# A change to a kernel

A Trainium2 kernel in raw Bass. Each change is traced through the code before it is run; then its result is given, and at the end why.

## The inputs

From the reference program:

~~~python
kernel_name = 'mk_perceiver_d2_seqx_r8_67aae6'
~~~

The reference program's inputs, by name, type and shape:

~~~text
x: float32 [1, 64, 128]
ctx_1024: float32 [1, 6272, 128]
mask_SxS2_ik0: int32 [64, 6272]
L0_xattn_W_q: float32 [128, 1024]
L0_xattn_W_k: float32 [128, 1024]
L0_xattn_W_v: float32 [128, 1024]
L0_xattn_W_o: float32 [1024, 128]
L0_attn_qkv: float32 [384, 128]
L0_attn_wo: float32 [128, 128]
L0_ffn_router_w: float32 [8, 128]
L0_ffn_gate_w: float32 [8, 512, 128]
L0_ffn_up_w: float32 [8, 512, 128]
L0_ffn_down_w: float32 [8, 128, 512]
L1_xattn_Wq: float32 [128, 1024]
L1_xattn_Wk: float32 [128, 1024]
L1_xattn_Wv: float32 [128, 1024]
L1_xattn_Wo: float32 [1024, 128]
L1_xattn_bo: float32 [128]
L1_attn_Wq: float32 [128, 128]
L1_attn_Wk: float32 [128, 128]
L1_attn_Wv: float32 [128, 128]
L1_attn_Wb: float32 [128, 4]
L1_attn_conv_w_q: float32 [128, 4]
L1_attn_conv_w_k: float32 [128, 4]
L1_attn_conv_w_v: float32 [128, 4]
L1_attn_fir_short_w: float32 [4, 32, 5]
L1_attn_fir_long_w: float32 [4, 32, 64]
L1_attn_mlp_w1: float32 [144, 128]
L1_attn_mlp_b1: float32 [128]
L1_attn_mlp_w2: float32 [128, 4]
L1_attn_mlp_b2: float32 [4]
L1_attn_logit_temp: float32 [1]
L1_attn_conv_res_logit: float32 [4]
L1_attn_rms_w: float32 [32]
L1_attn_Wo: float32 [128, 128]
L1_ffn_W_in: float32 [128, 512]
L1_ffn_b_in: float32 [512]
L1_ffn_W_out: float32 [512, 128]
L1_ffn_b_out: float32 [128]
~~~

## The kernel

This version passes the check below. Parts that the changes do not touch are left out, as marked.

~~~python
from contextlib import ExitStack
import numpy as np
import concourse.bass as bass
from concourse import mybir
P = 128
S = 64
D = 128
H = 16
DK = 64
PAIRS = H // 2
NK = 6272
KT = NK // P
CH = 7
TC = KT // CH
CK = TC * P
HALF = CK // 2
RT = H * S // P
EXPERTS = 8
FF = 512
FT = FF // P
AH, AD = 16, 8
DH, DD = 4, 32
FIR_S, FIR_L, TAPS = 5, 64, 4
SCALE_STEP = (CH - 1) * RT + 3
DOWN_AT = [(6 + e // 4, e % 4 * D) for e in range(EXPERTS - 1)] + [(0, D)]
WARM = [0, 6, 6, 14, 6, 6]
FLOOR = 0.08
MASKED = -1e20
MASK_SLOTS = 5
NEVER = -1e30
LN_EPS = 1e-5
HALF_SCALE = 2.0 ** 15
CTX_SCALE = 2.0 ** 14
ROUND = 12582912.0
ALU = mybir.AluOpType
ACT = mybir.ActivationFunctionType
AX = mybir.AxisListType.X
# ... lines 38 to 43 left out
CONST = {}
# ... lines 45 to 50 left out
CONST_W = _at
PARAM = {}
# ... lines 53 to 58 left out
PARAM_W = _at
def constants():
    t = np.zeros((P, CONST_W), np.float32)
    def put(name, value):
        a, b = CONST[name]
        t[:, a:b] = value
# ... lines 65 to 81 left out
def build(nc, dram):
    with ExitStack() as ctx:
        def sb(name, shape, dt=F32):
            return ctx.enter_context(nc.sbuf_tensor(name, shape, dt))
        sems = {}
        def sem(name):
            if name not in sems:
                sems[name] = ctx.enter_context(nc.semaphore(name))
            return sems[name]
        ps = ctx.enter_context(nc.psum_tensor("ps", [P, 8, 512], F32))
# ... lines 92 to 94 left out
        ctxN = sb("ctxN", [P, KT * D])
        ctxT_hi = sb("ctxT_hi", [P, NK], F32R)
        ctxT_lo = sb("ctxT_lo", [P, NK], F32R)
        maskb = sb("maskb", [P, NK], BF16)
        ctxN_parts = ctxN[:].bitcast(F16)
        scale_diag = maskb[:, 0:2 * D].bitcast(F32)
        scale_rows = maskb[:, 2 * D:4 * D].bitcast(F32)
        scaled = maskb[:, CK:3 * CK].bitcast(F32)
        ch_amax = sb("ch_amax", [P, CH + 1])
        ch_scale = sb("ch_scale", [P, 1])
        ch_back = sb("ch_back", [P, 1])
# ... lines 106 to 112 left out
        downT = moe[:, 2 * EXPERTS * FF:].rearrange("p (f d) -> p f d", d=D)
        ctxT_raw = moe[:, 0:NK]
        mask_raw = moe[:, NK:NK + MASK_SLOTS * CK].bitcast(I32)
        d_w = sb("d_w", [P, 5 * D])
        w1s = sb("w1s", [16, D])
        win = sb("win", [P, FT, D])
        wout = sb("wout", [P, FT, D])
        def C(name, rows=slice(0, P)):
            return cst[rows, CONST[name][0]:CONST[name][1]]
        def W(name, rows=slice(0, P)):
            return par[rows, PARAM[name][0]:PARAM[name][1]]
        ident = C("ident")
        regions = [[moe, EXPERTS * FF, 3 * EXPERTS * FF]]
        def late(rows, *shape):
            n = int(np.prod(shape))
            region = next(g for g in regions if g[2] - g[1] >= n)
            v = region[0][0:rows, region[1]:region[1] + n]
            region[1] += n
            return v.rearrange("p (a b) -> p a b", a=shape[0]) if len(shape) > 1 else v
# ... lines 132 to 138 left out
        GT_lo = sb("GT_lo", [P, RT, P], F32R)
        probs = sb("probs", [P, 2, CK])
        probsT = sb("probsT", [P, 2, CK])
        probsT_parts = probsT[:].rearrange("p b k -> p (b k)").bitcast(F16).rearrange("p (b h k) -> p b h k", b=2, h=2)
        rowmax = sb("rowmax", [P, 2])
        negmax = sb("negmax", [P, (CH + 1) * RT])
        alpha = sb("alpha", [P, CH * RT])
        chunksum = sb("chunksum", [P, CH * RT])
        den = sb("den", [P, RT])
        rden = sb("rden", [P, RT])
        U = sb("U", [P, RT, D])
        GT = U
        UT = sb("UT", [P, RT, P])
        OT = sb("OT", [P, PAIRS, 2, S])
        QT = OT[:, 0:4, :, :].rearrange("p j a s -> p (j a) s")
# ... lines 154 to 161 left out
        PT = probsT[:, 0, 0:4 * P].rearrange("p (j c) -> p j c", j=4)
# ... lines 163 to 192 left out
        R = late(P, S)
        Z = ctxN[:, 0:S * S].rearrange("p (g c) -> p g c", g=8)
# ... lines 195 to 228 left out
        DMAS = {"x": 1, "cst": 1, "par": 1, "in0": 2, "out0": 2, "in1": 2, "out1": 2, "small_attn": 1, "experts": 3,
                "delta": 2, "ffn": 2}
        def loaded(eng, *names):
            for name in names:
                eng.wait_ge(sem("ld_" + name), 16 * DMAS[name])
        @block.sync
        def _(sp):
            def load(name, dst, src):
                sp.dma_start(dst, dram[src]).then_inc(sem("ld_" + name), 16)
            load("x", x[:], "x")
            load("cst", cst[:], "cst")
            for c in range(CH):
                keys, slot = slice(c * CK, (c + 1) * CK), c % MASK_SLOTS
                landed = sem(f"ld_chunk{c}")
                sp.dma_start(ctxT_raw[:, keys], dram["ctxT"][:, keys]).then_inc(landed, 16)
                if c >= MASK_SLOTS:
                    sp.wait_ge(sem("mask_ready"), c - MASK_SLOTS + 1)
                for a in range(2):
                    sp.dma_start(mask_raw[a * S:(a + 1) * S, slot * CK:(slot + 1) * CK],
                                 dram["mask"][:, keys]).then_inc(landed, 16)
                sp.dma_start(ctxN[:, keys], dram["ctxN"][:, keys]).then_inc(landed, 16)
                if c == 0:
                    load("par", par[:], "par")
            for name, t, src in (("out0", wv, "wv0"), ("out0", wo, "wo0"), ("ffn", win, "win"), ("ffn", wout, "wout"),
                                 ("small_attn", a_w, "a_w"), ("delta", d_w, "d_w"), ("delta", w1s, "w1s")):
                load(name, t[:], src)
            sp.wait_ge(sem("ctxT_ready"), CH)
            sp.wait_ge(sem("mask_ready"), CH)
            load("experts", gateT, "gateT")
            load("experts", upT, "upT")
# ... lines 259 to 268 left out
        def flash_pe(pe, L):
            base = L * CH * RT
            scores_ready, exp_done = sem("scores_ready"), sem("exp_done")
            turned = [sem("turned_lo"), sem("turned_hi")]
            copied = [sem("copied_lo"), sem("copied_hi")]
            pv_done, u_added = sem("pv_done"), sem("u_added")
            def scores(c, r):
                n, b, first = c * RT + r, r % 2, isinstance(c, int) and c == 0
                if not (first and r < 2):
                    pe.wait_ge(exp_done if L else sem("masked"), base + n - 1)
                if first and r == RT // 2:
                    pe.wait_ge(sem("g_copied"), 3 * L + 3)
                if r == 0 and L == 0:
                    pe.wait_ge(sem("ctxT_ready"), c + 1)
                for h in range(2):
                    out = ps[:, 2 * b + h, 0:HALF]
                    keys = bass.ds(c * CK + h * HALF, HALF)
                    pe.matmul(out, GT_hi[:, r, :], ctxT_hi[:, keys], start=True, stop=False)
                    pe.matmul(out, GT_hi[:, r, :], ctxT_lo[:, keys], start=False, stop=False)
                    ins = pe.matmul(out, GT_lo[:, r, :], ctxT_hi[:, keys], start=False, stop=True)
                ins.then_inc(scores_ready, 1)
            def turn(c, r):
                n, b, first = c * RT + r, r % 2, isinstance(c, int) and c == 0
                pe.wait_ge(exp_done, base + n + 1)
                for part, tiles in enumerate((range(0, 4), range(4, TC))):
                    if not (first and r == 0):
                        pe.wait_ge(copied[part], base + n)
                    for k in tiles:
                        ins = pe.transpose(ps[:, 4 + part, (k % 4) * P:(k % 4 + 1) * P],
                                           probs[:, b, k * P:(k + 1) * P], ident)
                    ins.then_inc(turned[part], 1)
            def pv(c, r):
                n, b, first = c * RT + r, r % 2, isinstance(c, int) and c == 0
                if L == 1:
                    pe.wait_ge(sem("uppers"), 2 * n + 2)
                    if first and r == 0:
                        pe.wait_ge(sem("ctx_parts"), CH)
                    if not (first and r < 2):
                        pe.wait_ge(u_added, base + n - 1)
                    parts = ctxN_parts[:, bass.ds(2 * c * CK, 2 * CK)]
                    for p_part, c_part in ((0, 0), (0, 1), (1, 0)):
                        if p_part == 1:
                            pe.wait_ge(copied[0], base + n + 1)
                            pe.wait_ge(copied[1], base + n + 1)
                        for k in range(TC):
                            ins = pe.matmul(ps[:, 6 + b, 0:D], probsT_parts[:, b, p_part, k * P:(k + 1) * P],
                                            parts[:, c_part * CK + k * D:c_part * CK + (k + 1) * D],
                                            start=(c_part == 0 and p_part == 0 and k == 0),
                                            stop=(p_part == 1 and k == TC - 1))
                    ins.then_inc(pv_done, 1)
                    return
                pe.wait_ge(copied[0], base + n + 1)
                pe.wait_ge(copied[1], base + n + 1)
                if not (first and r < 2):
                    pe.wait_ge(u_added, base + n - 1)
                if L == 0 and isinstance(n, int) and n == SCALE_STEP:
                    pe.wait_ge(sem("scale_diag"), 1)
                    pe.matmul(ps[:, 6 + b, D:2 * D], C("ones"), scale_diag, start=True, stop=True)
# ... lines 327 to 330 left out
            def chunk(c, last=False):
                for r in range(RT):
                    if r < RT - 2:
                        scores(c, r + 2)
                    elif not last:
                        scores(c + 1, r + 2 - RT)
                    pv(c, r)
                    if r < RT - 1:
                        turn(c, r + 1)
                    elif not last:
                        turn(c + 1, 0)
            scores(0, 0)
            scores(0, 1)
            turn(0, 0)
            chunk(0)
            with pe.Fori(1, CH - 1) as c:
                chunk(c)
            chunk(CH - 1, last=True)
        def flash_act(act, L):
            base = L * CH * RT
            nm_ready, exp_done = sem("negmax_ready"), sem("exp_done")
            turned, copied, pv_done = sem("turned_lo"), sem("copied_lo"), sem("pv_done")
            def exps(c, r):
                n, b, first = c * RT + r, r % 2, isinstance(c, int) and c == 0
                act.wait_ge(nm_ready, base + n + 1)
                new = negmax[:, bass.ds(n + RT, 1)]
                act.activation(alpha[:, bass.ds(n, 1)], negmax[:, bass.ds(n, 1)], ACT.Exp, bias=new, scale=-1.0)
                pr = probs[:, b, :].rearrange("p (h k) -> p h k", h=2)
                if L and not (first and r < 2):
                    act.wait_ge(sem("turned_hi"), base + n - 1)
                act.activation(pr, ps[:, 2 * b:2 * b + 2, 0:HALF] if L else pr, ACT.Exp, bias=new, scale=DK ** -0.5,
                               accum_out=chunksum[:, bass.ds(n, 1)]).then_inc(exp_done, 1)
            def copy_lo(c, r):
                n, b, first = c * RT + r, r % 2, isinstance(c, int) and c == 0
                act.wait_ge(turned, base + n + 1)
                if not (first and r < 2):
                    act.wait_ge(pv_done, base + n - 1)
                if L == 1:
                    act.activation(probsT_parts[:, b, 0, 0:4 * P], ps[:, 4, :], ACT.Copy,
                                   scale=HALF_SCALE).then_inc(sem("uppers"), 1)
                    act.wait_ge(sem("turned_hi"), base + n + 1)
                    act.activation(probsT_parts[:, b, 0, 4 * P:CK], ps[:, 5, 0:(TC - 4) * P], ACT.Copy,
                                   scale=HALF_SCALE).then_inc(sem("uppers"), 1)
                    return
                act.copy(probsT[:, b, 0:4 * P], ps[:, 4, :]).then_inc(copied, 1)
                if L == 0:
                    act.wait_ge(sem("turned_hi"), base + n + 1)
                    act.copy(probsT[:, b, 4 * P:CK], ps[:, 5, 0:(TC - 4) * P]).then_inc(sem("copied_hi"), 1)
            def chunk(c, last=False):
                for r in range(RT):
                    copy_lo(c, r)
                    if r < RT - 1:
                        exps(c, r + 1)
                    elif not last:
                        exps(c + 1, 0)
            exps(0, 0)
            chunk(0)
            with act.Fori(1, CH - 1) as c:
                chunk(c)
            chunk(CH - 1, last=True)
        def flash_dve(dve, L):
            base = L * CH * RT
            scores_ready, nm_ready, rowmax_ready = sem("scores_ready"), sem("negmax_ready"), sem("rowmax")
            copied = [sem("copied_lo"), sem("copied_hi")]
            pv_done, u_added, den_added = sem("pv_done"), sem("u_added"), sem("den_added")
            def maximum(c, r):
                n, b, first = c * RT + r, r % 2, isinstance(c, int) and c == 0
                dve.wait_ge(scores_ready, base + n + 1)
                src = ps[:, 2 * b:2 * b + 2, 0:HALF]
                if L == 0:
                    if r == 0:
                        dve.wait_ge(sem("mask_ready"), c + 1)
                    if not (first and r < 2):
                        dve.wait_ge(sem("turned_hi"), base + n - 1)
                    masked = probs[:, b, :].rearrange("p (h k) -> p h k", h=2)
                    dve.tensor_tensor(masked, src, maskb[:, bass.ds(c * CK, CK)].rearrange("p (h k) -> p h k", h=2),
                                      ALU.add).then_inc(sem("masked"), 1)
                    dve.wait_ge(sem("masked"), base + n + 1)
                    src = masked
                dve.tensor_reduce(rowmax[:, b:b + 1], src, mybir.AxisListType.XY,
                                  ALU.max).then_inc(rowmax_ready, 1)
                dve.wait_ge(rowmax_ready, base + n + 1)
                dve.tensor_scalar(negmax[:, bass.ds(n + RT, 1)], rowmax[:, b:b + 1], -(DK ** -0.5),
                                  negmax[:, bass.ds(n, 1)], ALU.mult, ALU.min).then_inc(nm_ready, 1)
            def add(c, r):
                n, b, first = c * RT + r, r % 2, isinstance(c, int) and c == 0
                dve.wait_ge(sem("exp_done"), base + n + 1)
                if not first:
                    dve.wait_ge(den_added, base + n - RT + 1)
                dve.scalar_tensor_tensor(den[:, r:r + 1], den[:, r:r + 1], alpha[:, bass.ds(n, 1)],
                                         chunksum[:, bass.ds(n, 1)], ALU.mult, ALU.add).then_inc(den_added, 1)
                dve.wait_ge(pv_done, base + n + 1)
                if L == 0 and isinstance(n, int) and n == SCALE_STEP:
                    dve.tensor_copy(scale_rows, ps[:, 6 + b, D:2 * D]).then_inc(sem("scale_rows"), 1)
                if not first:
                    dve.wait_ge(u_added, base + n - RT + 1)
                dve.scalar_tensor_tensor(U[:, r, :], U[:, r, :], alpha[:, bass.ds(n, 1)],
                                         ps[:, 6 + b, 0:D], ALU.mult, ALU.add).then_inc(u_added, 1)
            def scale(r):
                dve.wait_ge(den_added, base + (CH - 1) * RT + r + 1)
                dve.reciprocal(rden[:, r:r + 1], den[:, r:r + 1]).then_inc(sem("den_inverted"), 1)
                dve.wait_ge(u_added, base + (CH - 1) * RT + r + 1)
                dve.wait_ge(sem("den_inverted"), L * RT + r + 1)
                dve.tensor_scalar(U[:, r, :], U[:, r, :], rden[:, r:r + 1], None, ALU.mult).then_inc(
                    sem("u_scaled"), 1)
            def lowers(c, r):
                n, b = c * RT + r, r % 2
                for part, (a, w) in enumerate(((0, 4 * P), (4 * P, CK - 4 * P))):
                    dve.wait_ge(sem("uppers"), 2 * n + part + 1)
                    dve.scalar_tensor_tensor(probsT_parts[:, b, 1, a:a + w], ps[:, 4 + part, 0:w], HALF_SCALE,
                                             probsT_parts[:, b, 0, a:a + w], ALU.mult,
                                             ALU.subtract).then_inc(copied[part], 1)
            def chunk(c, first=False, last=False):
                for r in range(RT):
                    if r < RT - 1:
                        maximum(c, r + 1)
                    elif not last:
                        maximum(c + 1, 0)
                    if r > 0:
                        add(c, r - 1)
                    elif not first:
                        add(c - 1, RT - 1)
                    if L == 1:
                        lowers(c, r)
                    elif r == 1 and not last:
                        channel_max(c + 1)
                    elif r == 0 and last:
                        channel_scales()
                    if last and r > 0:
                        scale(r - 1)
            def channel_max(c):
                dve.wait_ge(sem("ctxT_ready"), c + 1)
                dve.tensor_reduce(ch_amax[:, bass.ds(c, 1)], ctxT_hi[:, bass.ds(c * CK, CK)].bitcast(F32), AX,
                                  ALU.max, apply_absolute_value=True).then_inc(sem("ch_max"), 1)
            def channel_scales():
                whole = ch_amax[:, CH:CH + 1]
                steps = iter(range(CH + 1, CH + 6))
                dve.wait_ge(sem("ch_max"), CH)
                dve.tensor_reduce(whole, ch_amax[:, 0:CH], AX, ALU.max).then_inc(sem("ch_max"), 1)
                dve.wait_ge(sem("ch_max"), next(steps))
                dve.tensor_scalar(whole, whole, 1e-20, None, ALU.max).then_inc(sem("ch_max"), 1)
                dve.wait_ge(sem("ch_max"), next(steps))
                dve.tensor_scalar(whole.bitcast(I32), whole.bitcast(I32), 0x7F800000, None,
                                  ALU.bitwise_and).then_inc(sem("ch_max"), 1)
                dve.wait_ge(sem("ch_max"), next(steps))
                dve.reciprocal(ch_scale[:], whole).then_inc(sem("ch_max"), 1)
                dve.tensor_scalar(ch_back[:], whole, 1.0 / (CTX_SCALE * HALF_SCALE), None,
                                  ALU.mult).then_inc(sem("ch_back"), 1)
                dve.wait_ge(sem("ch_max"), next(steps))
                dve.tensor_scalar(ch_scale[:], ch_scale[:], CTX_SCALE, None, ALU.mult).then_inc(sem("ch_scale"), 1)
            if L == 0:
                channel_max(0)
            maximum(0, 0)
            chunk(0, first=True)
            with dve.Fori(1, CH - 1) as c:
                chunk(c)
            chunk(CH - 1, last=True)
            add(CH - 1, RT - 1)
            scale(RT - 1)
        def norm_dve(dve, seq, i):
            seq(dve.bn_stats(stats6[:], x[:]))
            seq(dve.bn_aggr(mv[:], stats6[:]))
            dve.tensor_scalar(veps[:], mv[:, 1:2], LN_EPS, None, ALU.add).then_inc(sem("ln_var"), 1)
            dve.wait_ge(sem("ln_rstd"), i + 1)
            dve.tensor_scalar(xn[:], x[:], mv[:, 0:1], rstd[:], ALU.subtract, ALU.mult).then_inc(sem("ln_xn"), 1)
            dve.wait_ge(sem("ln_turned"), i + 1)
            dve.tensor_copy(xnT[:], ps[:, 7, 0:P]).then_inc(sem("ln_xnT"), 1)
            dve.wait_ge(sem("ln_xnT"), i + 1)
        def norm_pool(pool, i):
            pool.wait_ge(sem("ln_var"), i + 1)
            pool.tensor_tensor(rstd[:], veps[:], C("power"), ALU.pow).then_inc(sem("ln_rstd"), 1)
        def stay_warm(pe, bank, k):
            for _ in range(k):
                pe.matmul(ps[:, bank, 0:P], ident, ident, start=True, stop=True)
        def norm_pe(pe, i):
            if i:
                stay_warm(pe, 2, WARM[i])
            pe.wait_ge(sem("ln_xn"), i + 1)
            pe.transpose(ps[:, 7, 0:P], xn[:], ident).then_inc(sem("ln_turned"), 1)
            stay_warm(pe, 2, 2)
        def fold_q_pe(pe, L, i, src):
            for j in range(PAIRS):
                ins = pe.matmul(ps[:, 0, j * S:(j + 1) * S], wq[:, j * P:(j + 1) * P], src[:, 0:S],
                                start=True, stop=True)
            ins.then_inc(sem("q_ready"), 1)
            stay_warm(pe, 6, 5)
            pe.wait_ge(sem("q_copied"), i + 1)
            for j in range(PAIRS):
                for par_ in range(2):
                    rows = slice(par_ * DK, (par_ + 1) * DK)
                    ins = pe.matmul(ps[:, 4 + par_, j * S:(j + 1) * S], wkT[rows, j, :], QT[rows, j, :],
                                    start=True, stop=True)
            ins.then_inc(sem("g_ready"), 1)
        def fold_q_dve(dve, seq, i):
            dve.wait_ge(sem("q_ready"), i + 1)
            dve.tensor_copy(QT.rearrange("p j s -> p (j s)"), ps[:, 0, :]).then_inc(sem("q_copied"), 1)
            dve.wait_ge(sem("g_ready"), i + 1)
            if i == 2:
                dve.tensor_copy(GT[:, 0:4, :].rearrange("p r c -> p (r c)"), ps[:, 4, :]).then_inc(
                    sem("g_copied"), 1)
                return
            seq(dve.tensor_copy(GT_hi[:, 0:4, :].rearrange("p r c -> p (r c)"), ps[:, 4, :]))
            for half in range(2):
                if half == 1:
                    dve.wait_ge(sem("g_copied"), 3 * i + 2)
                hi = GT_hi[:, 4 * half:4 * half + 4, :].rearrange("p r c -> p (r c)").bitcast(F32)
                dve.tensor_tensor(GT_lo[:, 4 * half:4 * half + 4, :].rearrange("p r c -> p (r c)"),
                                  ps[:, 4 + half, :], hi, ALU.subtract).then_inc(sem("g_copied"), 1)
        def fold_q_act(act, i):
            act.wait_ge(sem("g_ready"), i + 1)
            act.copy((GT if i == 2 else GT_hi)[:, 4:8, :].rearrange("p r c -> p (r c)"), ps[:, 5, :]).then_inc(
                sem("g_copied"), 1)
        def project_pe(pe, L, i):
            pe.wait_ge(sem("ut_copied"), 2 * i + 2)
            for j in range(PAIRS):
                for par_ in range(2):
                    h, g = 2 * j + par_, par_ * PAIRS + j
                    ins = pe.matmul(ps[par_ * DK:(par_ + 1) * DK, 2, j * S:(j + 1) * S],
                                    wv[:, h * DK:(h + 1) * DK], UT[:, g // 2, (g % 2) * S:(g % 2 + 1) * S],
                                    start=True, stop=True)
            ins.then_inc(sem("o_ready"), 1)
            for j in range(PAIRS):
                if j % (PAIRS // 2) == 0:
                    pe.wait_ge(sem("o_copied"), 2 * i + 1 + j // (PAIRS // 2))
                ins = pe.matmul(ps[:, 3, 0:D], OT[:, j, :, :].rearrange("p a s -> p (a s)"), wo[:, j, :],
                                start=(j == 0), stop=(j == PAIRS - 1))
            ins.then_inc(sem("y_ready"), 1)
        def project_dve(dve, i):
            dve.wait_ge(sem("o_ready"), i + 1)
            for part in range(2):
                js = slice(part * PAIRS // 2, (part + 1) * PAIRS // 2)
                dve.tensor_copy(OT[:, js, :, :], ps[:, 2, :].rearrange("p (j s) -> p j s", j=PAIRS)[:, js, :]
                                .unsqueeze(2).broadcast_to([P, PAIRS // 2, 2, S])).then_inc(sem("o_copied"), 1)
            dve.wait_ge(sem("y_ready"), i + 1)
        def turn_u_pe(pe, L):
            for r in range(RT):
                pe.wait_ge(sem("u_scaled"), L * RT + r + 1)
                ins = pe.transpose(ps[:, r // 4, (r % 4) * P:(r % 4 + 1) * P], U[:, r, :], ident)
                if r % 4 == 3:
                    ins.then_inc(sem("u_turned"), 1)
        def turn_u_dve(dve, seq, L):
            dve.wait_ge(sem("u_turned"), 2 * L + 1)
            ut, src = UT[:, 0:4, :].rearrange("p r c -> p (r c)"), ps[:, 0, :]
            if L == 1:
                dve.tensor_scalar(ut, src, ch_back[:], None, ALU.mult).then_inc(sem("ut_copied"), 1)
            else:
                dve.tensor_copy(ut, src).then_inc(sem("ut_copied"), 1)
        def turn_u_act(act, L):
            act.wait_ge(sem("u_turned"), 2 * L + 2)
            ut, src = UT[:, 4:8, :].rearrange("p r c -> p (r c)"), ps[:, 1, :]
            if L == 1:
                act.activation(ut, src, ACT.Copy, scale=ch_back[:]).then_inc(sem("ut_copied"), 1)
            else:
                act.copy(ut, src).then_inc(sem("ut_copied"), 1)
        @block.tensor
        def _(pe):
            pe.wait_ge(sem("cleared"), 2)
            for _ in range(12):
                pe.matmul(ps[:, 6, 0:P], U[:, 0, :], U[:, 0, :], start=True, stop=True)
            loaded(pe, "cst", "in0")
            norm_pe(pe, 0)
            pe.wait_ge(sem("ln_xnT"), 1)
            fold_q_pe(pe, 0, 0, xnT)
            stay_warm(pe, 6, 8)
            pe.wait_ge(sem("g_copied"), 2)
            flash_pe(pe, 0)
            turn_u_pe(pe, 0)
            loaded(pe, "out0")
            project_pe(pe, 0, 0)
            norm_pe(pe, 1)
            pe.wait_ge(sem("ln_xnT"), 2)
            loaded(pe, "small_attn")
            pe.matmul(ps[:, 0, 0:2 * D], xnT[:], a_w[:, 0:2 * D], start=True, stop=True)
            pe.matmul(ps[:, 1, 0:D], xnT[:], a_w[:, 2 * D:3 * D], start=True, stop=True).then_inc(sem("a_qkv"), 1)
            stay_warm(pe, 6, 6)
            pe.wait_ge(sem("a_rotated"), 1)
            pe.transpose(ps[:, 2, 0:P], qk[:, 0:D], ident)
            pe.transpose(ps[:, 2, P:2 * P], qk[:, D:2 * D], ident).then_inc(sem("a_turned"), 1)
            stay_warm(pe, 6, 6)
            pe.wait_ge(sem("a_kexp"), 1)
            for hh in range(2):
                ins = pe.matmul(ps[hh * S:(hh + 1) * S, 3, :], aqT[:, hh * S:(hh + 1) * S],
                                kexp[:, 8 * hh:8 * hh + 8, :], start=True, stop=True)
            ins.then_inc(sem("a_scores"), 1)
            stay_warm(pe, 6, 18)
            pe.wait_ge(sem("a_probs"), 1)
            for j in range(4):
# ... lines 618 to 636 left out
            def gate_up(e):
                b = e % 2
                if e >= 2:
                    pe.wait_ge(sem("m_h"), e - 1)
                for w, bank in ((gateT, 2 + b), (upT, 4 + b)):
                    for f in range(FT):
                        ins = pe.matmul(ps[:, bank, f * S:(f + 1) * S], w[:, (e * FT + f) * P:(e * FT + f + 1) * P],
                                        xnT[:, 0:S], start=True, stop=True)
                    ins.then_inc(sem("m_gate" if bank < 4 else "m_up"), 1)
            def down(e):
                pe.wait_ge(sem("m_h"), e + 1)
                for f in range(FT):
                    ins = pe.matmul(ps[:, DOWN_AT[e][0], DOWN_AT[e][1]:DOWN_AT[e][1] + D],
                                    hT[:, e % 2, f, :, :].rearrange("p a s -> p (a s)"), downT[:, e * FT + f, :],
                                    start=(f == 0), stop=(f == FT - 1))
                ins.then_inc(sem("m_down"), 1)
# ... lines 653 to 687 left out
            pe.wait_ge(sem("b_probs"), 1)
            pe.wait_ge(sem("f_wcopied"), 1)
            for j in range(4):
                ins = pe.transpose(ps[:, 4, j * P:(j + 1) * P], sm[:, 2 * j:2 * j + 2, :].rearrange("p a t -> p (a t)"),
                                   ident)
            ins.then_inc(sem("b_pturned"), 1)
            pe.wait_ge(sem("b_pcopied"), 1)
            for jj in range(2):
                rows = slice(jj * S, (jj + 1) * S)
                pe.matmul(ps[:, jj, :], xn[rows, :], PT[rows, :, :].rearrange("p j c -> p (j c)"), start=True,
                          stop=True).then_inc(sem("b_u"), 1)
            project_pe(pe, 1, 2)
            norm_pe(pe, 4)
            pe.wait_ge(sem("ln_xnT"), 5)
            loaded(pe, "delta")
            for i in range(3):
                ins = pe.matmul(ps[:, 0, i * S:(i + 1) * S], d_w[:, i * D:(i + 1) * D], xnT[:, 0:S],
                                start=True, stop=True)
            ins.then_inc(sem("d_qkv"), 1)
            pe.matmul(ps[:, 1, 0:S], W("wb"), xnT[:, 0:S], start=True, stop=True).then_inc(sem("d_beta"), 1)
            pe.wait_ge(sem("d_sq"), 1)
            pe.matmul(ps[:, 2, 0:2 * S], C("block32"), sq, start=True, stop=True).then_inc(sem("d_norm"), 1)
            for g in range(8):
                pe.wait_ge(sem("d_z"), g + 1)
                w = S - 8 * g
                pe.matmul(ps[:, g, 0:8 * w], C("block32"), Z[:, g, 0:8 * w], start=True,
                          stop=True).then_inc(sem("d_a"), 1)
            pe.wait_ge(sem("d_subst"), S - 1)
            pe.matmul(ps[0:S, 0, 0:DH * S], qkh[:, 1, :], qexp.rearrange("p h t -> p (h t)"), start=True,
                      stop=True).then_inc(sem("d_b"), 1)
            pe.transpose(ps[0:S, 1, 0:D], R, ident).then_inc(sem("d_uturned"), 1)
            pe.wait_ge(sem("d_fir"), 1)
            for i, src in ((0, loc[:, 0, :]), (1, loc[:, 1, :]), (3, vpad[:, FIR_L - 1:])):
                ins = pe.transpose(ps[0:S, 2, i * D:(i + 1) * D], src, ident)
            pe.wait_ge(sem("d_bcopied"), 1)
            pe.wait_ge(sem("d_ucopied"), 1)
            for h in range(DH):
                ins = pe.matmul(ps[0:S, 2, 2 * D + h * DD:2 * D + (h + 1) * DD], Bm[:, h, :],
                                u_s[:, h * DD:(h + 1) * DD], start=True, stop=True)
            ins.then_inc(sem("d_branches"), 1)
            pe.wait_ge(sem("d_stats"), 1)
            for h in range(DH):
                ins = pe.transpose(ps[0:16, 3, h * S:(h + 1) * S], st[:, h, :, :].rearrange("p a b -> p (a b)"),
                                   C("ident", slice(0, S))[:, 0:S])
            ins.then_inc(sem("d_sturned"), 1)
            pe.matmul(ps[:, 4, 0:DH * S], d_w[:, 4 * D:5 * D], xnT[:, 0:S].unsqueeze(1).broadcast_to([P, DH, S]),
                      start=True, stop=False)
            pe.wait_ge(sem("d_scopied"), 1)
            pe.matmul(ps[:, 4, 0:DH * S], w1s[:], statsT.rearrange("p h t -> p (h t)"), start=False,
                      stop=True).then_inc(sem("d_hidden"), 1)
            pe.wait_ge(sem("d_gelu"), 1)
            for h in range(DH):
                ins = pe.matmul(ps[0:S, 5, 4 * h:4 * h + 4], hg[:, h, :], W("w2"), start=True, stop=True)
            ins.then_inc(sem("d_gate"), 1)
            pe.wait_ge(sem("d_mixed"), 1)
            pe.transpose(ps[:, 6, 0:S], om, C("ident", slice(0, S))[:, 0:S]).then_inc(sem("d_mturned"), 1)
            pe.wait_ge(sem("d_mcopied"), 1)
            pe.matmul(ps[:, 5, 128:256], oT[:].rearrange("p a s -> p (a s)"), d_w[:, 3 * D:4 * D],
                      start=True, stop=True).then_inc(sem("d_y"), 1)
            norm_pe(pe, 5)
            for i in range(2):
                pe.wait_ge(sem("f_amx"), i + 1)
                pe.transpose(ps[0:1, 1, 0:P], amx[:], ident).then_inc(sem("f_amxT"), 1)
                pe.wait_ge(sem("f_amxr"), i + 1)
                pe.matmul(ps[:, 2, 0:1], C("ones", slice(0, 1)), amxr[:], start=True,
                          stop=True).then_inc(sem("f_amxb"), 1)
                if i == 0:
                    pe.wait_ge(sem("f_xq"), 1)
                    for f in range(FT):
                        ins = pe.matmul(ps[:, 3, f * S:(f + 1) * S], winq[:, f, :], xq[:, 0:S], start=True, stop=True)
                    ins.then_inc(sem("f_hidden"), 1)
            pe.wait_ge(sem("f_hq"), 1)
            for f in range(FT):
                ins = pe.matmul(ps[0:S, 4, 0:D], hid[:, f, :], wqo[:, f, :], start=(f == 0), stop=(f == FT - 1))
            ins.then_inc(sem("f_y"), 1)
        @block.gpsimd
        def _(pool):
            steps = [0]
            def pseq(ins):
                steps[0] += 1
                ins.then_inc(sem("pool_step"), 1)
                pool.wait_ge(sem("pool_step"), steps[0])
            pool.memset(den[:], 0.0).then_inc(sem("cleared"), 1)
            pool.memset(U[:], 0.0).then_inc(sem("cleared"), 1)
            pool.memset(negmax[:, 0:RT], 3e38).then_inc(sem("cleared"), 1)
            for i in range(3):
                pool.memset(qkv_pad[i][:, 0:TAPS - 1], 0.0).then_inc(sem("pads"), 1)
            pool.memset(vpad[:, 0:FIR_L - 1], 0.0).then_inc(sem("pads"), 1)
            loaded(pool, "cst")
            norm_pool(pool, 0)
            for c in range(CH):
                keys, slot = slice(c * CK, (c + 1) * CK), c % MASK_SLOTS
                pool.wait_ge(sem(f"ld_chunk{c}"), 4 * 16)
                pool.tensor_copy(ctxT_hi[:, keys], ctxT_raw[:, keys]).then_inc(sem("ctxT_upper"), 1)
                pool.wait_ge(sem("ctxT_upper"), c + 1)
                pool.tensor_tensor(ctxT_lo[:, keys], ctxT_raw[:, keys], ctxT_hi[:, keys].bitcast(F32),
                                   ALU.subtract).then_inc(sem("ctxT_ready"), 1)
                pool.tensor_scalar(maskb[:, keys], mask_raw[:, slot * CK:(slot + 1) * CK], 0.0, MASKED,
                                   ALU.is_equal, ALU.mult).then_inc(sem("mask_ready"), 1)
            pool.wait_ge(sem("ch_scale"), 1)
            pool.wait_ge(sem("masked"), 3 * RT)
            pool.tensor_tensor(scale_diag, ident, ch_scale[:].broadcast_to([P, P]),
                               ALU.mult).then_inc(sem("scale_diag"), 1)
            def split_context(c):
                pool.wait_ge(sem("pv_done"), (c + 1) * RT)
                keys = slice(c * CK, (c + 1) * CK)
                pseq(pool.tensor_tensor(scaled.rearrange("p (k d) -> p k d", d=D),
                                        ctxN[:, keys].rearrange("p (k d) -> p k d", d=D),
                                        scale_rows.unsqueeze(1).broadcast_to([P, TC, D]), ALU.mult))
                upper, lower = (ctxN_parts[:, (2 * c + i) * CK:(2 * c + i + 1) * CK] for i in range(2))
                pseq(pool.tensor_copy(upper, scaled))
                pool.tensor_tensor(lower, scaled, upper, ALU.subtract).then_inc(sem("ctx_parts"), 1)
                pool.wait_ge(sem("ctx_parts"), c + 1)
            pool.wait_ge(sem("scale_rows"), 1)
            for c in range(2):
                split_context(c)
            for i in range(1, 5):
                if i == 2:
                    for c in range(2, 4):
                        split_context(c)
                if i == 3:
                    pool.wait_ge(sem("u_turned"), 2)
                    pool.memset(den[:], 0.0).then_inc(sem("cleared"), 1)
                    pool.memset(U[:], 0.0).then_inc(sem("cleared"), 1)
                norm_pool(pool, i)
                if i == 2:
                    for c in range(4, CH):
                        split_context(c)
                if i == 3:
                    pool.wait_ge(sem("f_scales"), 1)
                    pool.wait_ge(sem("m_down"), EXPERTS)
                    for k, (w, q) in enumerate(((win, wqi), (wout, wqo))):
                        up, back = (wsc[:, m, k * FT:(k + 1) * FT].unsqueeze(2).broadcast_to([P, FT, D])
                                    for m in range(2))
                        pseq(pool.tensor_tensor(q, w[:], up, ALU.mult))
                        pseq(pool.tensor_scalar(q, q, ROUND, ROUND, ALU.add, ALU.subtract))
                        pseq(pool.tensor_scalar(q, q, -128.0, 127.0, ALU.max, ALU.min))
                        pool.tensor_tensor(q, q, back, ALU.mult).then_inc(sem("f_wq"), 1)
            pool.wait_ge(sem("d_khat"), 1)
            for g in range(8):
                w = S - 8 * g
                pool.tensor_tensor(Z[:, g, 0:8 * w].rearrange("p (t u) -> p t u", t=8),
                                   qkh[:, 1, 8 * g:8 * g + 8].unsqueeze(2).broadcast_to([P, 8, w]),
                                   kbneg[:, 8 * g:].unsqueeze(1).broadcast_to([P, 8, w]),
                                   ALU.mult).then_inc(sem("d_z"), 1)
            pool.wait_ge(sem("d_v"), 1)
            windows = bass.AP(tensor=vpad[:].tensor, offset=vpad[:].offset,
                              ap=[list(vpad[:].ap[0]), [1, S], [1, FIR_L]])
            pseq(pool.tensor_tensor(firp, windows, W("fir_l").unsqueeze(1).broadcast_to([P, S, FIR_L]), ALU.mult))
            half = FIR_L // 2
            pool.tensor_tensor(firp[:, :, 0:half], firp[:, :, 0:half], firp[:, :, half:FIR_L],
                               ALU.add).then_inc(sem("d_firp"), 1)
            pool.wait_ge(sem("d_msq"), 1)
            pool.tensor_tensor(orn[:], oms[:], pows[:], ALU.pow).then_inc(sem("d_mrn"), 1)
            norm_pool(pool, 5)
        @block.scalar
        def _(act):
            steps = [0]
            def seq(ins):
                steps[0] += 1
                ins.then_inc(sem("act_step"), 1)
                act.wait_ge(sem("act_step"), steps[0])
            act.dma_start(wq[:], dram["wq0"]).then_inc(sem("ld_in0"), 16)
            act.dma_start(wkT[:], dram["wkT0"]).then_inc(sem("ld_in0"), 16)
            fold_q_act(act, 0)
            act.wait_ge(sem("cleared"), 3)
            flash_act(act, 0)
            turn_u_act(act, 0)
            act.wait_ge(sem("a_shifted"), 1)
            act.activation(sm, sm2, ACT.Exp, scale=float(1.0 / np.sqrt(AD))).then_inc(sem("a_exp"), 1)
            act.wait_ge(sem("a_pturned"), 1)
            act.copy(PT.rearrange("p j c -> p (j c)"), ps[:, 4, :]).then_inc(sem("a_pcopied"), 1)
            act.wait_ge(sem("m_nlog"), 1)
            act.activation(eprob[:], ps[:, 0, 0:EXPERTS], ACT.Exp, bias=nlog[:]).then_inc(sem("m_exp"), 1)
            for e in range(EXPERTS):
                act.wait_ge(sem("m_gate"), e + 1)
                if e >= 2:
                    act.wait_ge(sem("m_h"), e - 1)
                act.activation(sg[:, e % 2, :], ps[:, 2 + e % 2, 0:FT * S], ACT.Silu).then_inc(sem("m_silu"), 1)
            fold_q_act(act, 1)
            flash_act(act, 1)
            turn_u_act(act, 1)
            fold_q_act(act, 2)
            act.wait_ge(sem("b_shifted"), 1)
            act.activation(sm, sm2, ACT.Exp, scale=DK ** -0.5).then_inc(sem("b_exp"), 1)
            act.wait_ge(sem("b_pturned"), 1)
            act.copy(PT.rearrange("p j c -> p (j c)"), ps[:, 4, :]).then_inc(sem("b_pcopied"), 1)
            act.wait_ge(sem("b_u"), 2)
# ... lines 876 to 903 left out
        def _(dve):
            steps = [0]
            def seq(ins):
                steps[0] += 1
                ins.then_inc(sem("dve_step"), 1)
                dve.wait_ge(sem("dve_step"), steps[0])
# ... lines 910 to 936 left out
            seq(dve.scalar_tensor_tensor(sm, sc, 0.0, C("later").unsqueeze(1).broadcast_to([P, 8, S]),
                                         ALU.is_equal, ALU.max))
            seq(dve.scalar_tensor_tensor(sm2, sm, NEVER, sc, ALU.mult, ALU.add))
            def shift(name):
                seq(dve.tensor_reduce(smx[:], sm2, AX, ALU.max))
                dve.tensor_tensor(sm2, sm2, smx[:].unsqueeze(2).broadcast_to([P, 8, S]),
                                  ALU.subtract).then_inc(sem(name), 1)
            def normalise(exp_name, name):
                dve.wait_ge(sem(exp_name), 1)
                seq(dve.tensor_reduce(ssum[:], sm, AX, ALU.add))
                seq(dve.reciprocal(smx[:], ssum[:]))
                dve.tensor_tensor(sm, sm, smx[:].unsqueeze(2).broadcast_to([P, 8, S]),
                                  ALU.mult).then_inc(sem(name), 1)
# ... lines 950 to 964 left out
            for k in range(2):
                dve.tensor_scalar(chosen[:, k, :], C("iota8"), topf[:, k:k + 1], None, ALU.is_equal)
                seq(dve.tensor_scalar(share[:, k, :], C("iota8"), topf[:, k:k + 1], top8[:, k:k + 1],
                                      ALU.is_equal, ALU.mult))
            dve.tensor_tensor(rt16[:, 0:EXPERTS], chosen[:, 0, :], chosen[:, 1, :], ALU.add)
            seq(dve.tensor_tensor(pairsum[:, 0:1], top8[:, 0:1], top8[:, 1:2], ALU.add))
# ... lines 971 to 974 left out
            def hidden(e):
                dve.wait_ge(sem("m_up"), e + 1)
                dve.wait_ge(sem("m_silu"), e + 1)
                if e >= 2:
                    dve.wait_ge(sem("m_down"), e - 1)
                for a in range(2):
                    ins = dve.tensor_tensor(hT[:, e % 2, :, a, :], sg[:, e % 2, :].rearrange("p (f s) -> p f s", f=FT),
                                            ps[:, 4 + e % 2, 0:FT * S].rearrange("p (f s) -> p f s", f=FT), ALU.mult)
                ins.then_inc(sem("m_h"), 1)
# ... lines 984 to 990 left out
            def add_experts(es, done):
                dve.wait_ge(sem("m_down"), done)
                for e in es:
                    bank, col = DOWN_AT[e]
                    seq(dve.scalar_tensor_tensor(x[:], ps[:, bank, col:col + D], coef[:, e:e + 1], x[:], ALU.mult,
                                                 ALU.add))
# ... lines 997 to 1026 left out
            dve.tensor_tensor(sm2, sc, smx[:].unsqueeze(2).broadcast_to([P, 8, S]),
                              ALU.subtract).then_inc(sem("b_shifted"), 1)
            dve.wait_ge(sem("f_wturned"), 1)
            dve.tensor_copy(winq.rearrange("p f c -> p (f c)"), ps[:, 5, :]).then_inc(sem("f_wcopied"), 1)
# ... lines 1031 to 1109 left out
            def stat(k):
                return st[:, :, :, k].rearrange("p h b -> p b h")
            def m16(k):
                return mom[:, k, :].rearrange("p (b h) -> p b h", b=4)
# ... lines 1114 to 1116 left out
            dve.tensor_scalar(stat(0), m16(0), 1.0, None, ALU.mult)
            seq(dve.tensor_tensor(c16, g16, mom[:, 0, :].unsqueeze(2).broadcast_to([S, 16, DD]), ALU.subtract))
            dve.tensor_scalar(stat(2), m16(1), 1.0 / DD, None, ALU.mult)
            seq(dve.tensor_tensor(cen, cen, cen, ALU.mult))
# ... lines 1121 to 1133 left out
            dve.tensor_tensor(gsm[:], gsm[:], gmx[:, 0, :].unsqueeze(2).broadcast_to([S, DH, 4]),
                              ALU.subtract).then_inc(sem("d_gshift"), 1)
            dve.wait_ge(sem("d_gexp"), 1)
            seq(dve.tensor_reduce(gmx[:, 0, :], gsm[:], AX, ALU.add))
# ... lines 1138 to 1162 left out
            def quantise(i, src, dst, name):
# ... lines 1164 to 1172 left out
                seq(dve.tensor_scalar(dst, src, qs[:, 1:2], ROUND, ALU.mult, ALU.add))
                seq(dve.tensor_scalar(dst, dst, ROUND, 32767.0, ALU.subtract, ALU.min))
                dve.tensor_scalar(dst, dst, -32768.0, qs[:, 2:3], ALU.max, ALU.mult).then_inc(sem(name), 1)
            quantise(0, xnT[:], xq, "f_xq")
# ... lines 1177 to 1181 left out
def kernel(**inputs):
# ... lines 1183 to 1185 left out
    def rows(name, width):
        return np.broadcast_to(a[name].reshape(1, width), (P, width))
    par = {
# ... lines 1189 to 1191 left out
        "rms_w": np.tile(rows("L1_attn_rms_w", DD), (1, DH)), "bo": rows("L1_xattn_bo", D),
# ... lines 1193 to 1196 left out
    def tiles(w):
        return w.reshape(-1, P, w.shape[1]).transpose(1, 0, 2)
# ... lines 1199 to 1220 left out
    for name, v in arrays.items():
        v = np.ascontiguousarray(v)
        feed[f"in_{name}"] = v
        dram[name] = nc.dram_tensor(f"in_{name}", v.shape, mybir.dt.from_np(v.dtype), kind="ExternalInput").ap()
    dram["out"] = nc.dram_tensor("out", (S, D), F32, kind="ExternalOutput").ap()
# ... lines 1226 to 1229 left out
~~~

## The check

Each version is built for the chip and then run in the instruction-level simulator with its race detector on. The run must end, and the outputs must be finite and agree with the reference within bounds. A version can fail by a data race, a semaphore race, a deadlock, NaN or inf, wrong values, a read of memory that it has not written, or a refusal by the build. The simulator fills memory that was never written with NaN and refuses most reads of bytes that still belong to an earlier tile.

## Change 1, to the kernel above

~~~diff
--- before.py
+++ after.py
@@ -454,6 +454,8 @@
                         lowers(c, r)
                     elif r == 1 and not last:
                         channel_max(c + 1)
+                    elif r == 4 and first:
+                        channel_max(0)
                     elif r == 0 and last:
                         channel_scales()
                     if last and r > 0:
@@ -478,8 +480,6 @@
                                   ALU.mult).then_inc(sem("ch_back"), 1)
                 dve.wait_ge(sem("ch_max"), next(steps))
                 dve.tensor_scalar(ch_scale[:], ch_scale[:], CTX_SCALE, None, ALU.mult).then_inc(sem("ch_scale"), 1)
-            if L == 0:
-                channel_max(0)
             maximum(0, 0)
             chunk(0, first=True)
             with dve.Fori(1, CH - 1) as c:
@@ -524,6 +524,14 @@
         def fold_q_dve(dve, seq, i):
             dve.wait_ge(sem("q_ready"), i + 1)
             dve.tensor_copy(QT.rearrange("p j s -> p (j s)"), ps[:, 0, :]).then_inc(sem("q_copied"), 1)
+            if i == 0:
+                dve.wait_ge(sem("ld_chunk0"), 4 * 16)
+                dve.tensor_copy(ctxT_hi[:, 0:CK], ctxT_raw[:, 0:CK]).then_inc(sem("ctxT_upper"), 1)
+                dve.tensor_scalar(maskb[:, 0:CK], mask_raw[:, 0:CK], 0.0, MASKED, ALU.is_equal,
+                                  ALU.mult).then_inc(sem("mask_ready"), 1)
+                dve.wait_ge(sem("ctxT_upper"), 1)
+                dve.tensor_tensor(ctxT_lo[:, 0:CK], ctxT_raw[:, 0:CK], ctxT_hi[:, 0:CK].bitcast(F32),
+                                  ALU.subtract).then_inc(sem("ctxT_ready"), 1)
             dve.wait_ge(sem("g_ready"), i + 1)
             if i == 2:
                 dve.tensor_copy(GT[:, 0:4, :].rearrange("p r c -> p (r c)"), ps[:, 4, :]).then_inc(
@@ -775,13 +783,15 @@
             pool.memset(vpad[:, 0:FIR_L - 1], 0.0).then_inc(sem("pads"), 1)
             loaded(pool, "cst")
             norm_pool(pool, 0)
-            for c in range(CH):
+            for c in range(1, CH):
                 keys, slot = slice(c * CK, (c + 1) * CK), c % MASK_SLOTS
                 pool.wait_ge(sem(f"ld_chunk{c}"), 4 * 16)
                 pool.tensor_copy(ctxT_hi[:, keys], ctxT_raw[:, keys]).then_inc(sem("ctxT_upper"), 1)
                 pool.wait_ge(sem("ctxT_upper"), c + 1)
+                pool.wait_ge(sem("ctxT_ready"), c)
                 pool.tensor_tensor(ctxT_lo[:, keys], ctxT_raw[:, keys], ctxT_hi[:, keys].bitcast(F32),
                                    ALU.subtract).then_inc(sem("ctxT_ready"), 1)
+                pool.wait_ge(sem("mask_ready"), c)
                 pool.tensor_scalar(maskb[:, keys], mask_raw[:, slot * CK:(slot + 1) * CK], 0.0, MASKED,
                                    ALU.is_equal, ALU.mult).then_inc(sem("mask_ready"), 1)
             pool.wait_ge(sem("ch_scale"), 1)
~~~

### Trace

1. The diff, hunk by hunk.
   - `chunk` (DVE flash): new branch `elif r == 4 and first: channel_max(0)`; touches `ch_amax` column 0, `ch_max`, `ctxT_ready`.
   - `channel_scales` tail: the early `if L == 0: channel_max(0)` goes.
   - `fold_q_dve`: for `i == 0`, DVE converts chunk 0: writes `ctxT_hi`, `maskb`, `ctxT_lo` columns 0:896; reads `ctxT_raw`, `mask_raw`; waits on `ld_chunk0` and `ctxT_upper`; increments `ctxT_upper`, `mask_ready`, `ctxT_ready`.
   - gpsimd: the loop starts at 1, with new waits `ctxT_ready >= c` and `mask_ready >= c`.

2. Does moving `channel_max(0)` disturb `ch_max`? In L=0 chunk 0, r=1 takes the `channel_max(c + 1)` branch and r=4 the new one. L=1 always takes `lowers`. The Fori chunks have `first=False`, so each does only its r=1 branch, for c+1 = 2 to 6. That makes 7 increments, each to its own column. `channel_scales` waits for `ch_max >= CH` = 7, which needs all of them, so the swapped order of columns 0 and 1 does not matter. `channel_max(0)` waits for `ctxT_ready >= 1`, already reached. Closed.

3. Are the new DVE operands legal? `tensor_copy` into an F32R tile, `tensor_scalar` from an I32 view into BF16, and a `tensor_tensor` over SBUF operands are the same forms as the Pool's. All start at partition 0, so both subtract inputs are in one quadrant. No PSUM is involved. Nothing forbids them.

4. Who writes the inputs of the DVE block? `dve.wait_ge(sem("ld_chunk0"), 4 * 16)` = 64. Sync issues four DMAs on that semaphore for c=0: ctxT, two mask halves, ctxN, each 16. The value 64 needs every one. `mask_raw[:, 0:CK]` is slot 0, so the range is right.

5. Can the new waits deadlock? DVE waits for chunk 0 after `q_copied`; the load of chunk 0 waits for nothing. PE makes the g matmuls from `q_copied`, independent of the conversion. Pool at c=1 waits for `ctxT_ready >= 1` and `mask_ready >= 1`, both given by DVE. Before that Pool does `norm_pool(pool, 0)`, which DVE needs before `q_ready`, and that comes before the loop. Sync at c=5 waits for `mask_ready >= 1`. No cycle appears.

6. `mask_ready` count. DVE gives value 1. Pool at c=1 waits for `mask_ready >= 1` before its own increment to 2, and so on to 7. Value k+1 therefore means chunks 0 to k. Sync's `c - MASK_SLOTS + 1` = 1 at c=5 means that DVE has read slot 0 before it is overwritten. DVE's `mask_ready >= 1` in `maximum` means its own write. Closed by `pool.wait_ge(sem("mask_ready"), c)`.

7. `ctxT_ready` count. The Pool subtract at c=1 stands behind `pool.wait_ge(sem("ctxT_ready"), c)` = 1, so value 1 can only be DVE's. Middle trip c=3: wait 3, increment to 4. Last, c=6: wait 6, increment to 7 = CH. PE's `ctxT_ready >= 1` for chunk 0 is thus met by DVE's subtract only. Closed.

8. `ctxT_upper` count. It now has two incrementing engines as well: DVE's copy of chunk 0 and Pool's copies of chunks 1 to 6. Waits: DVE `ctxT_upper >= 1`; Pool `ctxT_upper >= c + 1`. For Pool at c=1 the wait is 2; by then the possible increments are DVE's one and Pool's one, so both are needed. At c=6 it is 7, and again all seven are needed. These are sound.

9. The question is whether DVE's `ctxT_upper >= 1` can be met by Pool's copy at c=1. That copy is
   `pool.tensor_copy(ctxT_hi[:, keys], ctxT_raw[:, keys]).then_inc(sem("ctxT_upper"), 1)`
   and precedes both new Pool waits. In front of it stand only `norm_pool` (waits for `ln_var >= 1`, made by DVE long before `fold_q_dve`) and `ld_chunk1 >= 64`. Sync loads chunk 1 right after chunk 0 and `par` without any wait on the conversion, since `c >= MASK_SLOTS` is false for c=1. Nothing orders Pool's first increment after DVE's copy of chunk 0, nor after DVE's wait.
   So there is a schedule in which DVE is late (it must first receive `q_ready`), chunk 1 has landed, Pool's copy finishes first and sets `ctxT_upper` to 1. DVE's wait of 1 then passes without its own copy being complete.

10. Does DVE's queue order close it? Between copy and subtract DVE issues the `tensor_scalar` on the mask. The Trainium skill's VectorE page states that the drain is not a data-visibility fence and that a same-engine read after write without a semaphore can be stale. It also reports that one intervening DVE op removed this in measurement, but that is a timing observation rather than a completion increment that the wait could identify. The wait itself remains ambiguous: increments of two engines, unordered with each other, both reach 1.

11. The data side of the same fault: if the wait is met by Pool, the subtract reads `ctxT_hi[:, 0:CK]` with no ordering to the copy that writes it. This follows from the ambiguous wait, so it comes second to it. In the usual timing DVE's copy of chunk 0 would finish before Pool's copy of chunk 1, and the numbers would come out right; only the detector would complain.

12. Remaining place: the reuse of `maskb` by `scale_diag`. Pool writes it after `masked >= 3 * RT` = 24, so DVE has both written and read the columns 0:896. Closed.

13. Weighing. Counts for `mask_ready` and `ctxT_ready` are guarded, no cycle exists, operands are legal. `ctxT_upper` lacks the matching guard, and DVE's wait of 1 can be met by either DVE's or Pool's increment. The forecast is a semaphore race; a data race on `ctxT_hi` is the second possibility, arising from the same place.

Verdict before the run: it fails with a semaphore race (chance of passing: 8 in 100).

### Result

The version failed with a semaphore race.

~~~text
SemaphoreRace: Pool (I-2695) increments semaphore 213:ctxT_upper from 1 to 2 and is not ordered after DVE (I-3635)'s wait for it >= 1, which can be met by DVE (I-3632) (incremented it to 1) and also by this update: on hardware the wait may pass after either.
~~~

## Trying a fix

Step 9 found it: DVE (I-3632) is the chunk 0 copy, DVE (I-3635) holds the wait for `ctxT_upper >= 1`, and Pool (I-2695), the c=1 copy, increments semaphore 213 from 1 to 2. That increment must follow DVE's; guarding the copy keeps the moved conversion.

~~~diff
--- before.py
+++ after.py
@@ -787,4 +787,5 @@
                 keys, slot = slice(c * CK, (c + 1) * CK), c % MASK_SLOTS
                 pool.wait_ge(sem(f"ld_chunk{c}"), 4 * 16)
+                pool.wait_ge(sem("ctxT_upper"), c)
                 pool.tensor_copy(ctxT_hi[:, keys], ctxT_raw[:, keys]).then_inc(sem("ctxT_upper"), 1)
                 pool.wait_ge(sem("ctxT_upper"), c + 1)
~~~

At c=1 no Pool increment exists yet, so the new wait for 1 can be met only by DVE's copy. Pool's increment then follows the one that DVE's wait counts, which makes it safe. For c=2 to 6 the count was already reached by the previous trip. DVE's copy needs nothing from Pool's loop, so no cycle arises. `ctxT_ready` and `mask_ready` already have such guards. The remaining risk is a fault hidden behind the first, perhaps in left-out lines. Chance of passing: 91 in 100.

The patched version passed the check.

The run confirms that ordering Pool's increment after DVE's satisfies the check, and no second fault showed; the patched version was not run on a chip. The patch cures the fault. It gives up one overlap: Pool's c=1 copy can no longer precede the completion of DVE's chunk 0 copy. A separate semaphore for DVE's copy, with Pool's count lowered to `c`, would be another place to mend.

## Why change 1 failed

The rule: an increment that can also meet a wait must be ordered after that wait, or after the increments that it counted. The message states the first way, and the patch that passed uses the second. Before the change Pool alone raised `ctxT_upper`, and its wait for `c + 1` stood between one copy and the next.

On a chip the wait in the failing version would no longer prove the copy complete. Whether wrong data would follow is unsettled, and not run.

The trace in hindsight. Step 9 decided it, and the message names that pair.

Step 9's list leaves out `loaded(pool, "cst")`, which waits for nothing of DVE's. Steps 2, 4, 6 and 7 hold on a recount.

The second fault, in step 11, an unordered read of `ctxT_hi`, depends on the ambiguous wait. The patched version does not have it, since DVE's wait for 1 can now be met by DVE's own copy alone. The result settles step 10's doubt for the checker: the intervening `tensor_scalar` does not excuse the wait. It settles nothing for the chip.

To carry over. When part of a loop moves to a second engine but keeps the loop's counting semaphore, check for each wait whether the other engine's next increment is ordered after it, or after the increments that it counts; a guard placed behind that increment does not help.
